# A change to a kernel

A Trainium2 kernel in raw Bass. Each change is traced through the code before it is run; then its result is given, and at the end why.

## The inputs

From the reference program:

~~~python
kernel_name = 'mk_seq_postln_d4_jaxref_r8_d5fde8'
~~~

The reference program's inputs, by name, type and shape:

~~~text
L0_attn_x: float32 [16, 256, 128]
L0_attn_w_down_q: float32 [64, 128]
L0_attn_w_down_kv: float32 [64, 128]
L0_attn_w_up_q: float32 [1024, 64]
L0_attn_w_up_k: float32 [1024, 64]
L0_attn_w_up_v: float32 [1024, 64]
L0_attn_w_out: float32 [128, 1024]
L0_attn_ln_scale: float32 [128]
L0_attn_ln_bias: float32 [128]
L0_ffn_norm_scale: float32 [128]
L0_ffn_w_router: float32 [8, 128]
L0_ffn_w_up: float32 [8, 512, 128]
L0_ffn_w_down: float32 [8, 128, 256]
L1_attn_Wq: float32 [128, 128]
L1_attn_bq: float32 [128]
L1_attn_Wk: float32 [128, 128]
L1_attn_bk: float32 [128]
L1_attn_Wv: float32 [128, 128]
L1_attn_bv: float32 [128]
L1_attn_Wo: float32 [128, 128]
L1_attn_bo: float32 [128]
L1_ffn_centroids: float32 [8, 128]
L1_ffn_routing_bias: float32 [8]
L1_ffn_Wfc_r: float32 [8, 512, 128]
L1_ffn_Wproj_r: float32 [8, 128, 512]
L1_ffn_Wfc_sh: float32 [2, 512, 128]
L1_ffn_Wproj_sh: float32 [2, 128, 512]
L2_attn_Wq: float32 [128, 128]
L2_attn_Wk: float32 [128, 128]
L2_attn_Wv: float32 [128, 128]
L2_attn_Wo: float32 [128, 128]
L2_attn_Wg: float32 [16, 128]
L2_attn_bg: float32 [16]
L2_ffn_router_w: float32 [128, 8]
L2_ffn_router_b: float32 [8]
L2_ffn_w1: float32 [8, 128, 128]
L2_ffn_b1: float32 [8, 128]
L2_ffn_w2: float32 [8, 128, 128]
L2_ffn_b2: float32 [8, 128]
L3_attn_Wq: float32 [128, 128]
L3_attn_bq: float32 [128]
L3_attn_Wk: float32 [128, 128]
L3_attn_bk: float32 [128]
L3_attn_Wv: float32 [128, 128]
L3_attn_bv: float32 [128]
L3_attn_Wa: float32 [16, 128]
L3_attn_ba: float32 [16]
L3_attn_Wb: float32 [16, 128]
L3_attn_bb: float32 [16]
L3_attn_conv_q: float32 [128, 1, 4]
L3_attn_conv_k: float32 [128, 1, 4]
L3_attn_conv_v: float32 [128, 1, 4]
L3_attn_Wo: float32 [128, 128]
L3_attn_bo: float32 [128]
L3_ffn_gate_W: float32 [128, 8]
L3_ffn_W1: float32 [8, 128, 64]
L3_ffn_b1: float32 [8, 64]
L3_ffn_W2: float32 [8, 64, 128]
L3_ffn_b2: float32 [8, 128]
L3_ffn_Ws1: float32 [128, 64]
L3_ffn_bs1: float32 [64]
L3_ffn_Ws2: float32 [64, 128]
L3_ffn_bs2: float32 [128]
L3_ffn_route_scale: float32 []
~~~

## The kernel

This version passes the check below. Parts that the changes do not touch are left out, as marked.

~~~python
from contextlib import ExitStack
import concourse.bass as bass
from concourse import mybir
from concourse.alu_op_type import AluOpType as ALU
F32 = mybir.dt.float32
F16 = mybir.dt.float16
U32 = mybir.dt.uint32
ACT = mybir.ActivationFunctionType
AX_X = mybir.AxisListType.X
P = 128
D = 128
SEQS, SEQ = 16, 256
TOK = SEQS * SEQ
BLK = 512
TPB = BLK // P
NBLK = TOK // BLK
SPB = BLK // SEQ
E = 8
HEADS0, DH0, RANK0 = 16, 64, 64
PAIRS = HEADS0 // 2
UNITS = PAIRS * 2 * SPB
DH = 8
CH0 = 4
CH1 = 4
NSH = 2
CAP = max(int(TOK * 1.25 / E), 4)
STEPS = 8
CPT = 2
TURNS = SEQ // (STEPS * CPT)
NSTEP = STEPS * CPT
LN_EPS = 1e-5
UNIT_FILL = (0, 1, 1, 1)
NORM_FILL = (24, 30, 18, 16, 18, 16)
TURNED_FILL = 4
SCAN_FILL = 14
RMS_EPS = 1e-6
L2_EPS = 1e-6
NEG = -1.0e30
# ... lines 39 to 41 left out
    def __init__(self, sem, per=1):
        self.sem, self.per = sem, per
    def at(self, turn, n=0):
        return turn * self.per + (n + 1)
class Steps:
    def __init__(self, eng, sem, turn, per):
        self.eng, self.sem, self.turn, self.per, self.n = eng, sem, turn, per, 0
    def do(self, instruction):
        instruction.then_inc(self.sem, 1)
        self.n += 1
    def sync(self):
        self.eng.wait_ge(self.sem, self.turn * self.per + self.n)
    def end(self):
        assert self.n == self.per, (self.n, self.per)
def build(nc, t, out):
    with ExitStack() as ctx:
        def sb(name, shape, dt=F32):
            return ctx.enter_context(nc.sbuf_tensor(name, shape, dt))
        def sem(name):
            return ctx.enter_context(nc.semaphore(name))
        ident = sb("ident", [P, P])
        rope_sin = sb("rope_sin", [P, SEQ])
        head_ones = sb("head_ones", [P, P])
        iota8 = sb("iota8", [P, E])
        sel_pair = sb("sel_pair", [E, E // 2, P])
        cols = sb("cols", [P, 24])
        wd0 = sb("wd0", [P, P])
        big1 = sb("big1", [P, CPT * STEPS * SEQS * (DH + 1)])
        wup0 = big1[:, 0:HEADS0 * DH0]
        vo0 = big1[:, HEADS0 * DH0:2 * HEADS0 * DH0].rearrange("p (a m) -> p a m", a=PAIRS)
        rope_cos = big1[:, 2 * HEADS0 * DH0:2 * HEADS0 * DH0 + SEQ]
        gated_keys = [big1[:, h * STEPS * SEQS * (DH + 1):(h + 1) * STEPS * SEQS * (DH + 1)]
                      .rearrange("p (t b e) -> p t b e", t=STEPS, b=SEQS) for h in range(CPT)]
        wr0 = sb("wr0", [P, E])
        big0 = sb("big0", [P, 5 * TOK])
        def parts(o, e, c):
            both = big0[:, o:o + e * c * P].bitcast(F16)
            return [both[:, n * e * c * P:(n + 1) * e * c * P].rearrange("p (e c m) -> p e c m", e=e, c=c)
                    for n in range(2)]
        up0 = parts(0, E, CH0)
        o = E * CH0 * P
        dn0 = parts(o, E, 2)
        o += E * 2 * P
        NE1 = E + NSH
        up1 = parts(o, NE1, CH1)
        o += NE1 * CH1 * P
        dn1 = parts(o, NE1, CH1)
        o += NE1 * CH1 * P
        up0_raw = big0[:, o:o + E * CH0 * P]
        dn0_raw = big0[:, o:o + E * 2 * P]
        assert o + E * CH0 * P <= 5 * TOK
        hist = [big0[:, n * TOK:(n + 1) * TOK] for n in range(5)]
        w1a = sb("w1a", [P, 4, P])
        bo1 = sb("bo1", [P, P])
        wr1 = sb("wr1", [P, E])
        rb1 = sb("rb1", [P, E])
        w2a = sb("w2a", [P, 2, P])
        wv2 = sb("wv2", [P, DH, P])
        wg2 = sb("wg2", [P, P])
        wo2 = sb("wo2", [P, DH, P])
        wr2 = sb("wr2", [P, E])
        rb2 = sb("rb2", [P, E])
        up2 = sb("up2", [P, E, P])
        dn2 = sb("dn2", [P, E, P])
        b1_2 = sb("b1_2", [P, E])
        b2_2 = sb("b2_2", [E, P])
        w3a = sb("w3a", [P, 3, P])
        wab3 = sb("wab3", [P, 2, P])
        conv3 = sb("conv3", [P, 3, 4])
        wo3 = sb("wo3", [P, DH, P])
        wr3 = sb("wr3", [P, E])
        up3 = sb("up3", [P, E // 2, P])
        dn3 = sb("dn3", [P, E // 2, P])
        b1_3 = sb("b1_3", [P, E // 2])
        b2_3 = sb("b2_3", [E + 1, P])
        ws1_3 = sb("ws1_3", [P, 64])
        ws2_3 = sb("ws2_3", [64, P])
        sel_e = sb("sel_e", [P, DH, P])
        LNS, LNB, RMSW, BQ1, BK1, BV1, BG2, BQ3, BK3, BV3, BA3, BB3, BO3, BS3, RS3 = range(15)
        def col(n):
            return cols[:, n:n + 1]
        x_tok = sb("x_tok", [P, TPB, P])
        x_new = sb("x_new", [P, TPB, P])
        x_t = sb("x_t", [P, BLK])
        x_in = sb("x_in", [P, TPB, P])
        x_out = sb("x_out", [P, TPB, P])
        x_parts = x_out[:, :, :].rearrange("p t m -> p (t m)").bitcast(F16)
        x_h, x_l = x_parts[:, 0:BLK], x_parts[:, BLK:2 * BLK]
        keep = sb("keep", [P, TOK // P, P])
        gate2 = sb("gate2", [P, TOK // P, E])
        stats = sb("stats", [P, TPB, 6])
        mv = sb("mv", [P, TPB, 2])
        vare = sb("vare", [P, TPB])
        rstd = sb("rstd", [P, TPB])
        eps_ln = sb("eps_ln", [P, TPB])
        eps_rms = sb("eps_rms", [P, TPB])
        mhalf = sb("mhalf", [P, 8])
        phalf = sb("phalf", [P, 8])
        ones = sb("ones", [P, 1])
        euler = sb("euler", [P, TPB])
        table_scratch = sb("table_scratch", [P, 8])
        gate_scratch = sb("gate_scratch", [P, 1])
        score = sb("score", [P, TPB, E])
        score_r = sb("score_r", [P, TPB, E])
        top8 = sb("top8", [P, TPB, E])
        top8i = sb("top8i", [P, TPB, E], U32)
        top8f = sb("top8f", [P, TPB, 2])
        oh = sb("oh", [P, 2, TPB, E])
        ohs = sb("ohs", [P, 2, TPB, E])
        two = sb("two", [P, 2, TPB])
        dif = sb("dif", [P, TPB])
        wts = sb("wts", [P, 2, TPB])
        gates = sb("gates", [P, TPB, E])
        wides = [sb(f"wide{n}", [P, 2 * BLK]) for n in range(8)]
        room = [wides[n // 2][:, (n % 2) * BLK:(n % 2 + 1) * BLK] for n in range(16)]
        up1_raw = wides[8 - NE1 // 2:]
        keep_f = keep[:, :, :].rearrange("p k m -> p (k m)")
        dn1_raw = [keep_f[:, n * 2 * CH1 * P:(n + 1) * 2 * CH1 * P] for n in range(E // 2)] + [wides[2][:, :]]
        assert len(dn1_raw) == NE1 // 2 and 8 - NE1 // 2 > 2
        ps = [ctx.enter_context(nc.psum_tensor(f"ps{n}", [P, BLK], F32)) for n in range(8)]
        def tiles(ap):
            return ap.rearrange("p (t m) -> p t m", t=TPB)
        def halves(ap):
            return ap.rearrange("p (s q) -> p s q", s=2)
        loaded_x = Count(sem("loaded_x"))
        w_small = sem("w_small")
        w_up = [sem(f"w_up{n}") for n in range(1 + (E + NSH) // 2)]
        w_dn = [sem(f"w_dn{n}") for n in range(1 + (E + NSH) // 2)]
        w_late = sem("w_late")
        consts = sem("consts")
        vo_mm = sem("vo_mm")
        vo_done = sem("vo_done")
        x_taken = Count(sem("x_taken"))
        high_done, split_done, pool_split = sem("high_done"), sem("split_done"), sem("pool_split")
        class Norms:
            def __init__(self, tag, calls, turned):
                self.var = Count(sem(tag + "_var"), calls)
                self.rstd = Count(sem(tag + "_rstd"), calls)
                self.x = Count(sem(tag + "_x"), calls * TPB)
                self.tr = Count(sem(tag + "_tr"), turned)
                self.xt = Count(sem(tag + "_xt"), turned)
        def norm_stats(dve, st, nm, i, c, src):
            for k in range(TPB):
                st.do(dve.bn_stats(stats[:, k, :], src[:, k, :]))
            st.sync()
            st.do(dve.memset(gate_scratch[:, :], 0.0))
            for k in range(TPB):
                last = dve.bn_aggr(mv[:, k, :], stats[:, k, :])
                if k < TPB - 1:
                    st.do(last)
                else:
                    last.then_inc(nm.var.sem, 1)
        def rms_stats(dve, st, nm, i, c, src, sq):
            for k in range(TPB):
                last = dve.tensor_tensor_reduce(out=sq[:, k, :], in0=src[:, k, :], in1=src[:, k, :],
                                                scale=1.0 / D, scalar=0.0, op0=ALU.mult, op1=ALU.add,
                                                accum_out=mv[:, k, 1:2])
                if k < TPB - 1:
                    st.do(last)
                else:
                    last.then_inc(nm.var.sem, 1)
        def norm_rstd(pool, st, nm, i, c, eps):
            pool.wait_ge(nm.var.sem, nm.var.at(i, c))
            st.do(pool.tensor_tensor(vare[:, :], mv[:, :, 1], eps[:, :], ALU.add))
            st.sync()
            pool.tensor_tensor(rstd[:, :], vare[:, :], mhalf[:, 0:TPB], ALU.pow).then_inc(nm.rstd.sem, 1)
        def norm_apply(dve, st, nm, i, c, src, dst, centre=True):
            dve.wait_ge(nm.var.sem, nm.var.at(i, c))
            dve.wait_ge(nm.rstd.sem, nm.rstd.at(i, c))
            for k in range(TPB):
                if centre:
                    last = dve.tensor_scalar(dst[:, k, :], src[:, k, :], mv[:, k, 0:1], rstd[:, k:k + 1],
                                             ALU.subtract, ALU.mult)
                else:
                    last = dve.tensor_scalar(dst[:, k, :], src[:, k, :], rstd[:, k:k + 1], None, ALU.mult)
                last.then_inc(nm.x.sem, 1)
            dve.wait_ge(nm.x.sem, nm.x.at(i, TPB * c + TPB - 1))
        def norm_transpose(pe, nm, i, c, r, src, bank):
            if nm is n1:
                keep_warm(pe, bank, NORM_FILL[r])
            elif nm is n2:
                keep_warm_32(pe, bank, 5)
            else:
                keep_warm_32(pe, ps[3], 5)
            for k in range(TPB):
                pe.wait_ge(nm.x.sem, nm.x.at(i, TPB * c + k))
                last = pe.transpose(bank[:, k * P:(k + 1) * P], src[:, k, :], ident[:, :])
            last.then_inc(nm.tr.sem, 1)
            if nm is n1:
                keep_warm(pe, ps[7], TURNED_FILL)
            else:
                keep_warm_32(pe, ps[7], 1)
        def load_table(act, n, function):
            act.activation(table_scratch[:, n:n + 1], ones[:, :], function)
        def norm_copy(act, nm, i, r, dst, bank, scale=None, bias=None):
            act.wait_ge(nm.tr.sem, nm.tr.at(i, r))
            if scale is None:
                last = act.activation(dst[:, :], bank[:, :], ACT.Copy)
            else:
                last = act.activation(dst[:, :], bank[:, :], ACT.Identity, scale=scale,
                                      bias=0.0 if bias is None else bias)
            last.then_inc(nm.xt.sem, 1)
        def raw_parts():
            flat = lambda v: v.rearrange("p e c m -> p (e c m)")
            yield w_up[0], up0_raw, flat(up0[0]), flat(up0[1])
            for raws, arrived, w in ((up1_raw, w_up[1:], up1), (dn1_raw, w_dn[1:], dn1)):
                for n, raw in enumerate(raws):
                    two_e = slice(2 * n, 2 * n + 2)
                    yield arrived[n], raw[:, :], flat(w[0][:, two_e]), flat(w[1][:, two_e])
            yield w_dn[0], dn0_raw, flat(dn0[0]), flat(dn0[1])
        RAWS, POOL_RAWS = 2 + 2 * (NE1 // 2), 3
        def by_pool(n):
            return 1 <= n <= POOL_RAWS
        def hidden_parts(n):
            both = room[n].bitcast(F16)
            return both[:, 0:BLK], both[:, BLK:2 * BLK]
        def split_down(pe, bank, n, w, first, last_chunk, high, low):
            h_h, h_l = hidden_parts(n)
            pe.wait_ge(*high)
            for k in range(TPB):
                for m in range(2):
                    pe.matmul(bank[:, k * P:(k + 1) * P], h_h[:, k * P:(k + 1) * P], w[m],
                              start=(first and k == 0 and m == 0), stop=False, skip_group_check=True)
            pe.wait_ge(*low)
            for k in range(TPB):
                last = pe.matmul(bank[:, k * P:(k + 1) * P], h_l[:, k * P:(k + 1) * P], w[0],
                                 start=False, stop=last_chunk, skip_group_check=True)
            return last
        def low_1_done(i, n):
            if n < CH1:
                return h1_first.sem, h1_first.at(i, n)
            return h1_l[n % 2].sem, h1_l[n % 2].at(i, (n - CH1) // 2)
        def low_1(eng, i, x, odd):
            for n in range(CH1 * x + odd, CH1 * (x + 1), 2) if x else range(CH1):
                eng.wait_ge(h1.sem, h1.at(i, n))
                high, low = hidden_parts(n % (2 * CH1))
                if n < CH1 * x + 2 and x >= 2:
                    eng.wait_ge(dn1_mm.sem, dn1_mm.at(i, x - 2))
                eng.tensor_tensor(low, room[8 + n % 4][:, :], high, ALU.subtract).then_inc(low_1_done(i, n)[0], 1)
        def high_x(act, i, c):
            act.wait_ge(n1.xt.sem, n1.xt.at(i, 1 if c == 0 else 3))
            act.activation(x_h[:, :], x_t[:, :], ACT.Copy).then_inc(xh.sem, 1)
        def low_x(dve, i, c):
            dve.wait_ge(xh.sem, xh.at(i, c))
            dve.tensor_tensor(x_l[:, :], x_t[:, :], x_h[:, :], ALU.subtract).then_inc(xl.sem, 1)
        def split_mm(pe, bank, w, e, c, i, call, first):
            if first:
                pe.wait_ge(xh.sem, xh.at(i, call))
            pe.matmul(bank[:, :], w[0][:, e, c, :], x_h[:, :], start=True, stop=False)
            pe.matmul(bank[:, :], w[1][:, e, c, :], x_h[:, :], start=False, stop=False)
            if first:
                pe.wait_ge(xl.sem, xl.at(i, call))
            return pe.matmul(bank[:, :], w[0][:, e, c, :], x_l[:, :], start=False, stop=True)
        def keep_warm(pe, bank, count):
            for _ in range(count):
                pe.matmul(bank[:, :], up0[0][:, 0, 0, :], up0[0][:, 0, :, :], start=True, stop=True)
        def keep_warm_32(pe, bank, count):
            for _ in range(count):
                pe.matmul(bank[:, :], ident[:, :], sel_e[:, 0:4, :], start=True, stop=True)
        def router_mm(pe, src_t, w, bank, done):
            for k in range(TPB):
                last = pe.matmul(bank[:, k * E:(k + 1) * E], src_t[:, k * P:(k + 1) * P], w[:, :],
                                 start=True, stop=True)
            last.then_inc(done.sem, 1)
        def top_two(dve, st, src):
            st.sync()
            st.do(dve.memset(gate_scratch[:, :], 0.0))
            for k in range(TPB):
                st.do(dve.max(top8[:, k, :], src[:, k, :]))
            st.sync()
            st.do(dve.memset(gate_scratch[:, :], 0.0))
            for k in range(TPB):
                st.do(dve.max_index(top8i[:, k, :], top8[:, k, :], src[:, k, :]))
            st.sync()
            st.do(dve.tensor_copy(top8f[:, :, :], top8i[:, :, 0:2]))
            st.sync()
            for n in range(2):
                st.do(dve.tensor_tensor(oh[:, n, :, :], iota8[:, :].unsqueeze(1).to_broadcast([P, TPB, E]),
                                        top8f[:, :, n:n + 1].to_broadcast([P, TPB, E]), ALU.is_equal))
        def pick_two(dve, st, src):
            st.sync()
            for n in range(2):
                st.do(dve.tensor_tensor(ohs[:, n, :, :], oh[:, n, :, :], src[:, :, :], ALU.mult))
            st.sync()
            st.do(dve.tensor_reduce(two[:, :, :].rearrange("p n t -> p (n t)"),
                                    ohs[:, :, :, :].rearrange("p n t e -> p (n t) e"), AX_X, ALU.add))
        def soft_two(dve, st, first, second, done):
            st.sync()
            dve.tensor_tensor(dif[:, :], first, second, ALU.subtract).then_inc(done.sem, 1)
        def soft_act(act, i, dif_done, done):
            act.wait_ge(dif_done.sem, dif_done.at(i))
            act.activation(wts[:, 0, :], dif[:, :], ACT.Sigmoid)
            act.activation(wts[:, 1, :], dif[:, :], ACT.Sigmoid, scale=-1.0).then_inc(done.sem, 1)
        def soft_in(dve, st, first, second, done):
            st.sync()
            dve.tensor_tensor(dif[:, :], second, first, ALU.subtract).then_inc(done.sem, 1)
        def soft_pool(pool, i, dif_done, done):
            pool.wait_ge(dif_done.sem, dif_done.at(i))
            pool.tensor_tensor(wts[:, 1, :], euler[:, 0:TPB], dif[:, :], ALU.pow).then_inc(done.sem, 1)
        def soft_out(dve, st, i, done):
            dve.wait_ge(done.sem, done.at(i))
            st.do(dve.tensor_scalar(dif[:, :], wts[:, 1, :], 1.0, None, ALU.add))
            st.sync()
            st.do(dve.reciprocal(wts[:, 0, :], dif[:, :]))
            st.sync()
            st.do(dve.tensor_tensor(wts[:, 1, :], wts[:, 1, :], wts[:, 0, :], ALU.mult))
            st.sync()
        def gate_sum(dve, st, dst):
            for n in range(2):
                st.do(dve.tensor_tensor(ohs[:, n, :, :], oh[:, n, :, :],
                                        wts[:, n, :].unsqueeze(2).to_broadcast([P, TPB, E]), ALU.mult))
            st.sync()
            st.do(dve.tensor_tensor(dst, ohs[:, 0, :, :], ohs[:, 1, :, :], ALU.add))
        def gated_add(dve, st, y, gate, src, dst):
            st.sync()
            for k in range(TPB):
                last = dve.scalar_tensor_tensor(out=dst[:, k, :], in0=y[:, k * P:(k + 1) * P],
                                                scalar=gate[:, k, :], in1=src[:, k, :],
                                                op0=ALU.mult, op1=ALU.add)
                if k < TPB - 1:
                    st.do(last)
            return last
        n1 = Norms("n1", 7, 6)
        xh, xl = Count(sem("xh"), 2), Count(sem("xl"), 2)
        c_mm, c_cp = Count(sem("c_mm")), Count(sem("c_cp"))
        qk_mm = Count(sem("qk_mm"), 2 * PAIRS)
        qk_cp = Count(sem("qk_cp"), 2 * PAIRS)
        qk_cos = Count(sem("qk_cos"), 2 * PAIRS)
        qk_swap = Count(sem("qk_swap"), 2 * PAIRS)
        qk_sin = Count(sem("qk_sin"), 2 * PAIRS)
        qk_rot = Count(sem("qk_rot"), 2 * PAIRS)
        sc_mm = Count(sem("sc_mm"), UNITS)
        sc_max = Count(sem("sc_max"), UNITS)
        pr_exp = Count(sem("pr_exp"), UNITS)
        pr_norm = Count(sem("pr_norm"), UNITS)
        pt_mm = Count(sem("pt_mm"), UNITS)
        pt_cp = Count(sem("pt_cp"), UNITS)
        pv_mm = Count(sem("pv_mm"), UNITS)
        ov_cp = Count(sem("ov_cp"), PAIRS)
        y0_mm = Count(sem("y0_mm"), PAIRS)
        r0_mm, d0, s0 = Count(sem("r0_mm")), Count(sem("d0")), Count(sem("s0"))
        up0_mm = Count(sem("up0_mm"), 2 * E)
        sl0 = Count(sem("sl0"), 2 * E)
        h0 = Count(sem("h0"), 2 * E)
        h0_h, h0_l = Count(sem("h0_h"), 2 * E), Count(sem("h0_l"), 2 * E)
        dn0_mm = Count(sem("dn0_mm"), E)
        acc0 = Count(sem("acc0"), E)
        qkv1_mm = Count(sem("qkv1_mm"), 3)
        qkv1_sq = Count(sem("qkv1_sq"), 2)
        qkv1_f = Count(sem("qkv1_f"), 3)
        qk1, co1_mm, ov1, y1_mm = Count(sem("qk1")), Count(sem("co1_mm")), Count(sem("ov1")), Count(sem("y1_mm"))
        r1_mm, rt1, rsig1 = Count(sem("r1_mm")), Count(sem("rt1")), Count(sem("rsig1"))
        d1, s1 = Count(sem("d1")), Count(sem("s1"))
        up1_mm = Count(sem("up1_mm"), CH1 * NE1)
# ... lines 396 to 426 left out
        fix_mm, fixed, s2_done = sem("fix_mm"), sem("fixed"), sem("s2_done")
# ... lines 428 to 472 left out
        HS = SEQS // 2
# ... lines 474 to 478 left out
        def wide(n):
            return wides[n][:, :].rearrange("p (t b e) -> p t b e", t=STEPS, b=SEQS)
# ... lines 481 to 594 left out
            def per_seq(n, t, g):
                v = hist[n].rearrange("p (b t) -> p b t", b=SEQS)[:, g * HS:(g + 1) * HS, bass.ds(t, 1)]
                return v.to_broadcast([P, HS, DH])
            def read_out(i, n):
                h, k = n // STEPS, n % STEPS
                for g in range(2):
                    last = pool.tensor_tensor(wide(4 + h)[:, k, g * HS:(g + 1) * HS, :],
                                              st3[g][(n + 1) % 2][:, :, 0:DH],
                                              per_seq(0, i * NSTEP + n, g), ALU.mult)
                last.then_inc(read.sem, 1)
            def delta_pool(i):
                for n in range(NSTEP):
                    for g in range(2):
                        pool.wait_ge(state[g].sem, i * NSTEP + (n + 1))
                        pool.tensor_tensor(decayed[g][:, :, :], st3[g][n % 2][:, :, 0:DH],
                                           per_seq(3, i * NSTEP + n, g), ALU.mult).then_inc(decay[g].sem, 1)
                    if n >= 1:
                        read_out(i, n - 1)
                for g in range(2):
                    pool.wait_ge(state[g].sem, i * NSTEP + (NSTEP + 1))
                read_out(i, NSTEP - 1)
# ... lines 616 to 641 left out
                def copy_qk(p, w):
                    n = 2 * p + w
                    act.wait_ge(qk_mm.sem, qk_mm.at(i, n))
                    if n >= 2:
                        act.wait_ge(qk_rot.sem, qk_rot.at(i, n - 2))
                        act.wait_ge(qk_cos.sem, qk_cos.at(i, n - 2))
                    act.activation(qa[w][:, :], ps[w][:, :], ACT.Copy).then_inc(qk_cp.sem, 1)
# ... lines 649 to 708 left out
                def gelu_1(x):
                    for n in range(CH1 * x, CH1 * (x + 1)):
                        act.wait_ge(up1_mm.sem, up1_mm.at(i, n))
                        if x >= 2 and n % CH1 == 0:
                            act.wait_ge(dn1_mm.sem, dn1_mm.at(i, x - 2))
                        if n >= 4:
                            act.wait_ge(*low_1_done(i, n - 4))
                        act.activation(room[8 + n % 4][:, :], ps[n % 4][:, :], ACT.Gelu)
                        act.activation(hidden_parts(n % (2 * CH1))[0], ps[n % 4][:, :],
                                       ACT.Gelu).then_inc(h1.sem, 1)
# ... lines 719 to 766 left out
            def copy_rep(i, h):
                act.wait_ge(rep_mm.sem, rep_mm.at(i, h))
                for g in range(2):
                    for e in range(4):
                        for dst, bank in ((wide(h), ps[g]), (gated_keys[h], ps[2 + g])):
                            act.activation(dst[:, :, :, 4 * g + e],
                                           bank[:, e * P:(e + 1) * P].rearrange("p (b t) -> p t b", b=SEQS),
                                           ACT.Copy)
                bvv = hist[2].rearrange("p (b t) -> p t b", b=SEQS)
                act.activation(gated_keys[h][:, :, :, DH], bvv[:, bass.ds(i * NSTEP + h * STEPS, STEPS), :],
                               ACT.Copy).then_inc(rep_cp.sem, 1)
            def delta_act(i, last):
                for h in range(CPT):
                    if h == 0:
                        copy_rep(i, 1)
                    elif not last:
                        copy_rep(i + 1, 0)
                    act.wait_ge(o3_mm.sem, o3_mm.at(i, h))
                    o3v = hist[0].rearrange("p (b t) -> p b t", b=SEQS)
                    act.activation(o3v[:, :, bass.ds(i * NSTEP + h * STEPS, STEPS)],
                                   ps[4 + h][:, 0:STEPS * SEQS].rearrange("p (b t) -> p b t", b=SEQS),
                                   ACT.Identity, bias=col(BO3)).then_inc(o3.sem, 1)
# ... lines 789 to 809 left out
        def _(pe):
            pe.wait_ge(w_small, 16 * 22)
            for p in range(PAIRS):
                src = (room[1] if p < 4 else room[2])[:, (p % 4) * P:(p % 4 + 1) * P]
                for j in range(2):
                    rows = slice(j * 64, j * 64 + 64)
                    last = pe.matmul(ps[p // 4][rows, (p % 4) * P:(p % 4 + 1) * P],
                                     room[0][rows, p * RANK0:(p + 1) * RANK0], src[rows, :],
                                     start=True, stop=True)
            last.then_inc(vo_mm, 1)
            pe.wait_ge(vo_done, 2)
            pe.wait_ge(split_done, RAWS - POOL_RAWS)
            pe.wait_ge(pool_split, POOL_RAWS)
            with pe.Fori(0, NBLK) as i:
                norm_transpose(pe, n1, i, 0, 0, x_new, ps[6])
                pe.wait_ge(n1.xt.sem, n1.xt.at(i, 0))
                pe.matmul(ps[7][:, :], wd0[:, :], h_t[:, :], start=True, stop=True)
                for k in range(TPB):
                    last = pe.matmul(ps[5][:, k * RANK0:(k + 1) * RANK0], h_t[:, k * P:(k + 1) * P],
                                     wd0[:, RANK0:2 * RANK0], start=True, stop=True)
                last.then_inc(c_mm.sem, 1)
                pe.wait_ge(c_cp.sem, c_cp.at(i))
                def project(p, w):
                    rows = slice(w * 64, w * 64 + 64)
                    if p >= 1:
                        pe.wait_ge(qk_cp.sem, qk_cp.at(i, 2 * (p - 1) + w))
                    pe.matmul(ps[w][:, :], wup0[rows, p * P:(p + 1) * P], c_t[rows, :],
                              start=True, stop=True).then_inc(qk_mm.sem, 1)
                project(0, 0)
                project(0, 1)
                project(1, 0)
                for n in range(UNITS + 6):
                    if n < UNITS:
                        p, j, s = n // 4, (n // 2) % 2, n % 2
                        rows = slice(j * 64, j * 64 + 64)
                        pe.wait_ge(qk_rot.sem, qk_rot.at(i, 2 * p + 1))
                        if n >= 2:
                            pe.wait_ge(pr_exp.sem, pr_exp.at(i, n - 2))
                        q_r, k_r = rot[0][p % 2], rot[1][p % 2]
                        for q in range(2):
                            last = pe.matmul(ps[2 + n % 2][:, q * SEQ:(q + 1) * SEQ],
                                             q_r[rows, s * SEQ + q * P:s * SEQ + (q + 1) * P],
                                             k_r[rows, s * SEQ:(s + 1) * SEQ], start=True, stop=True)
                        last.then_inc(sc_mm.sem, 1)
                    if 0 <= n - 2 < UNITS:
                        m = n - 2
                        if m >= 2:
                            pe.wait_ge(pt_cp.sem, pt_cp.at(i, m - 2))
                        keep_warm(pe, ps[4 + m % 2], UNIT_FILL[n % 4])
                        pe.wait_ge(pr_norm.sem, pr_norm.at(i, m))
                        for kt in range(2):
                            for q in range(2):
                                last = pe.transpose(ps[4 + m % 2][:, kt * SEQ + q * P:kt * SEQ + (q + 1) * P],
                                                    ex[m % 2][:, q * SEQ + kt * P:q * SEQ + (kt + 1) * P],
                                                    ident[:, :])
                        last.then_inc(pt_mm.sem, 1)
                    if 0 <= n - 3 < UNITS:
                        m = n - 3
                        p, j, s = m // 4, (m // 2) % 2, m % 2
                        pe.wait_ge(pt_cp.sem, pt_cp.at(i, m))
                        if m % 4 == 0 and p >= 1:
                            pe.wait_ge(ov_cp.sem, ov_cp.at(i, p - 1))
                        for kt in range(2):
                            last = pe.matmul(ps[6][j * 64:j * 64 + 64, s * SEQ:(s + 1) * SEQ],
                                             ck[:, (2 * s + kt) * RANK0:(2 * s + kt + 1) * RANK0],
                                             pts[m % 2][:, kt * SEQ:(kt + 1) * SEQ],
                                             start=(kt == 0), stop=(kt == 1))
                        last.then_inc(pv_mm.sem, 1)
                    if n % 4 == 0 and n // 4 + 1 < PAIRS:
                        project(n // 4 + 1, 1)
                    if n % 4 == 3 and n // 4 + 2 < PAIRS:
                        project(n // 4 + 2, 0)
                    if n >= 6 and (n - 6) % 4 == 3 and n - 6 < UNITS:
                        p = (n - 6) // 4
                        pe.wait_ge(ov_cp.sem, ov_cp.at(i, p))
                        for k in range(TPB):
                            last = pe.matmul(ps[7][:, k * P:(k + 1) * P], ovs[:, k * P:(k + 1) * P],
                                             vo0[:, p, :], start=(p == 0 and k == 0), stop=(p == PAIRS - 1),
                                             skip_group_check=True)
                        last.then_inc(y0_mm.sem, 1)
                norm_transpose(pe, n1, i, 2, 1, x_new, ps[6])
                pe.wait_ge(n1.xt.sem, n1.xt.at(i, 1))
                router_mm(pe, x_t, wr0, ps[7], r0_mm)
                def up_0(e):
                    for c in range(2):
                        n = 2 * e + c
                        if n >= 2:
                            pe.wait_ge(h0.sem, h0.at(i, n - 2))
                        for g in range(2):
                            last = split_mm(pe, ps[2 * c + g], up0, e, 2 * g + c, i, 0, n == 0 and g == 0)
                        last.then_inc(up0_mm.sem, 1)
                up_0(0)
                for e in range(E):
                    if e + 1 < E:
                        up_0(e + 1)
                    if e >= 2:
                        pe.wait_ge(acc0.sem, acc0.at(i, e - 2))
                    for c in range(2):
                        n = 2 * e + c
                        last = split_down(pe, ps[4 + e % 2], 2 + n % 4, [w[:, e, c, :] for w in dn0],
                                          c == 0, c == 1, (h0_h.sem, h0_h.at(i, n)), (h0_l.sem, h0_l.at(i, n)))
                    last.then_inc(dn0_mm.sem, 1)
                norm_transpose(pe, n1, i, 3, 2, x_tok, ps[6])
                pe.wait_ge(n1.xt.sem, n1.xt.at(i, 2))
                for w in range(3):
                    pe.matmul(ps[w][:, :], w1a[:, w, :], x_t[:, :], start=True, stop=True).then_inc(qkv1_mm.sem, 1)
                pe.wait_ge(qk1.sem, qk1.at(i))
                pe.matmul(ps[3][:, :], head_ones[:, :], room[0][:, :], start=True, stop=True).then_inc(co1_mm.sem, 1)
                pe.wait_ge(ov1.sem, ov1.at(i))
                for k in range(TPB):
                    last = pe.matmul(ps[4][:, k * P:(k + 1) * P], room[5][:, k * P:(k + 1) * P], w1a[:, 3, :],
                                     start=True, stop=True)
                last.then_inc(y1_mm.sem, 1)
                norm_transpose(pe, n1, i, 4, 3, x_tok, ps[6])
                pe.wait_ge(n1.xt.sem, n1.xt.at(i, 3))
                router_mm(pe, x_t, wr1, ps[7], r1_mm)
                def up_1(x):
                    for c in range(CH1):
                        n = CH1 * x + c
                        if n >= CH1:
                            pe.wait_ge(h1.sem, h1.at(i, n - CH1))
                        split_mm(pe, ps[n % 4], up1, x, c, i, 1, n == 0).then_inc(up1_mm.sem, 1)
                up_1(0)
                for x in range(NE1):
                    if x + 1 < NE1:
                        up_1(x + 1)
                    o = max(x - 1, 0)
                    if o >= 2 and x >= 2:
                        pe.wait_ge(acc1.sem, acc1.at(i, o - 2))
                    for c in range(CH1):
                        n = CH1 * x + c
                        last = split_down(pe, ps[4 + o % 2], n % (2 * CH1), [w[:, x, c, :] for w in dn1],
                                          c == 0 and x != 1, c == CH1 - 1,
                                          (h1.sem, h1.at(i, n)), low_1_done(i, n))
                    last.then_inc(dn1_mm.sem, 1)
                norm_transpose(pe, n1, i, 5, 4, x_tok, ps[6])
                pe.wait_ge(n1.xt.sem, n1.xt.at(i, 4))
                for w, wt in enumerate((w2a[:, 0, :], w2a[:, 1, :], wg2[:, :])):
                    pe.matmul(ps[w][:, :], wt, x_t[:, :], start=True, stop=True).then_inc(qk2_mm.sem, 1)
                def value_2(j):
                    if j >= 2:
                        pe.wait_ge(kv2.sem, kv2.at(i, j - 2))
                    pe.matmul(ps[3 + j % 2][:, :], wv2[:, j, :], x_t[:, :], start=True, stop=True).then_inc(v2_mm.sem, 1)
                value_2(0)
                value_2(1)
                for j in range(DH):
                    if j + 2 < DH:
                        value_2(j + 2)
                    if j == 0:
                        keep_warm(pe, ps[7], SCAN_FILL)
                    pe.wait_ge(qs2.sem, qs2.at(i, j))
                    for k in range(TPB):
                        last = pe.matmul(ps[7][:, k * P:(k + 1) * P], room[9 + j % 2][:, k * P:(k + 1) * P],
                                         wo2[:, j, :], start=(j == 0 and k == 0), stop=(j == DH - 1),
                                         skip_group_check=True)
                    last.then_inc(y2_mm.sem, 1)
                norm_transpose(pe, n1, i, 6, 5, x_tok, ps[6])
                pe.wait_ge(n1.xt.sem, n1.xt.at(i, 5))
                router_mm(pe, x_t, wr2, ps[7], r2_mm)
            pe.wait_ge(s2_done, 1)
            for n in range(2):
                last = pe.matmul(ps[0][0:E, n:n + 1], load2[:, n, :], ones[:, :], start=True, stop=True)
            last.then_inc(fix_mm, 1)
            pe.wait_ge(w_late, 16 * 17)
            with pe.Fori(0, NBLK) as i:
                def turn_2(e):
                    pe.wait_ge(xm2.sem, xm2.at(i, e))
                    if e >= 2:
                        pe.wait_ge(xm2_cp.sem, xm2_cp.at(i, e - 2))
                    for k in range(TPB):
                        last = pe.transpose(ps[6 + e % 2][:, k * P:(k + 1) * P],
                                            room[e % 2][:, k * P:(k + 1) * P], ident[:, :])
                    last.then_inc(xm2_mm.sem, 1)
                turn_2(0)
                for k in range(TPB):
                    last = pe.transpose(ps[4][0:E, k * P:(k + 1) * P], gates[:, k, :], ident[:, :])
                last.then_inc(gt2_mm.sem, 1)
                for e in range(E + 1):
                    if e + 1 < E:
                        turn_2(e + 1)
                    if e == 1:
                        pe.wait_ge(gt2.sem, gt2.at(i))
                        for k in range(TPB):
                            last = pe.matmul(ps[5][:, k * P:(k + 1) * P], gt[0:E, k * P:(k + 1) * P],
                                             b2_2[:, :], start=True, stop=True)
                        last.then_inc(bias2_mm.sem, 1)
                    if e < E:
                        pe.wait_ge(xm2_cp.sem, xm2_cp.at(i, e))
                        if e >= 2:
                            pe.wait_ge(h2.sem, h2.at(i, e - 2))
                        pe.matmul(ps[e % 2][:, :], up2[:, e, :], room[2 + e % 2][:, :],
                                  start=True, stop=True).then_inc(up2_mm.sem, 1)
                    if e >= 1:
                        m = e - 1
                        pe.wait_ge(h2.sem, h2.at(i, m))
                        if m >= 2:
                            pe.wait_ge(acc2.sem, acc2.at(i, m - 2))
                        for k in range(TPB):
                            last = pe.matmul(ps[2 + m % 2][:, k * P:(k + 1) * P],
                                             room[4 + m % 2][:, k * P:(k + 1) * P], dn2[:, m, :],
                                             start=True, stop=True)
                        last.then_inc(dn2_mm.sem, 1)
                norm_transpose(pe, n2, i, 0, 0, x_tok, ps[6])
                pe.wait_ge(n2.xt.sem, n2.xt.at(i))
                for w in range(5):
                    wt = w3a[:, w, :] if w < 3 else wab3[:, w - 3, :]
                    pe.matmul(ps[w][:, :], wt, x_t[:, :], start=True, stop=True).then_inc(pre3_mm.sem, 1)
                pe.wait_ge(sq3.sem, sq3.at(i))
                for w in range(2):
                    for k in range(TPB):
                        last = pe.matmul(ps[5][:, w * TPB + k:w * TPB + k + 1],
                                         room[6 + w][:, k * P:(k + 1) * P], ones[:, :], start=True, stop=True)
                last.then_inc(ss3_mm.sem, 1)
                pe.wait_ge(rn3.sem, rn3.at(i))
                for w in range(2):
                    for k in range(TPB):
                        n = w * TPB + k
                        last = pe.matmul(ps[6 + w][:, k * P:(k + 1) * P], rn[:, n:n + 1].to_broadcast([P, P]),
                                         ident[:, :], start=True, stop=True)
                    last.then_inc(rb3_mm.sem, 1)
            def replicate(i, h, first):
                if first:
                    pe.wait_ge(taken3.sem, NBLK)
                else:
                    pe.wait_ge(rep_cp.sem, i * CPT + h)
                for n, src in enumerate((hist[1], hist[4])):
                    kv = src.rearrange("p (b t) -> p b t", b=SEQS)[:, :, bass.ds(i * NSTEP + h * STEPS, STEPS)]
                    for e in range(DH):
                        last = pe.matmul(ps[2 * n + e // 4][:, (e % 4) * P:(e % 4 + 1) * P], sel_e[:, e, :], kv,
                                         start=True, stop=True)
                last.then_inc(rep_mm.sem, 1)
            def project_3(i, h):
                pe.wait_ge(read.sem, read.at(i, STEPS * (h + 1) - 1))
                for e in range(DH):
                    last = pe.matmul(ps[4 + h][:, 0:STEPS * SEQS], wo3[:, e, :],
                                     wide(4 + h)[:, :, :, e].rearrange("p t b -> p b t"),
                                     start=(e == 0), stop=(e == DH - 1))
                last.then_inc(o3_mm.sem, 1)
            def delta_pe(i, last):
                replicate(i, 1, False)
                project_3(i, 0)
                if not last:
                    replicate(i + 1, 0, False)
                project_3(i, 1)
            replicate(0, 0, True)
            with pe.Fori(0, TURNS - 1) as i:
                delta_pe(i, False)
            delta_pe(TURNS - 1, True)
            with pe.Fori(0, NBLK) as i:
                pe.wait_ge(o3_st.sem, o3_st.at(i))
                for k in range(TPB):
                    last = pe.transpose(ps[6][:, k * P:(k + 1) * P], room[0][:, k * P:(k + 1) * P], ident[:, :])
                last.then_inc(o3_tr.sem, 1)
                norm_transpose(pe, n4, i, 0, 0, x_tok, ps[6])
                pe.wait_ge(n4.xt.sem, n4.xt.at(i))
                router_mm(pe, x_t, wr3, ps[7], r3_mm)
                for p in range(E // 2 + 1):
                    if p >= 2:
                        pe.wait_ge(h3.sem, h3.at(i, p - 2))
                    if p < E // 2:
                        last = pe.matmul(ps[p % 2][:, :], up3[:, p, :], x_t[:, :], start=True, stop=True)
                    else:
                        last = pe.matmul(ps[p % 2][0:64, :], ws1_3[:, :], x_t[:, :], start=True, stop=True)
                    last.then_inc(up3_mm.sem, 1)
                pe.wait_ge(g3.sem, g3.at(i))
                for k in range(TPB):
                    last = pe.transpose(ps[4][0:E, k * P:(k + 1) * P], gates[:, k, :], ident[:, :])
                last.then_inc(gt3_mm.sem, 1)
                pe.wait_ge(gt3.sem, gt3.at(i))
                def gate_rows(p):
                    if p >= 2:
                        pe.wait_ge(hg3.sem, hg3.at(i, p - 2))
                    pe.matmul(ps[2 + p % 2][:, :], sel_pair[:, p, :], gt[0:E, :],
                              start=True, stop=True).then_inc(gb3_mm.sem, 1)
                gate_rows(0)
                gate_rows(1)
                pe.wait_ge(h3.sem, h3.at(i, E // 2))
                for k in range(TPB):
                    pe.matmul(ps[5][:, k * P:(k + 1) * P], gt[0:E + 1, k * P:(k + 1) * P], b2_3[:, :],
                              start=(k == 0), stop=False, skip_group_check=True)
                for k in range(TPB):
                    last = pe.matmul(ps[5][:, k * P:(k + 1) * P], room[5][0:64, k * P:(k + 1) * P],
                                     ws2_3[:, :], start=False, stop=False, skip_group_check=True)
                last.then_inc(dn3_mm.sem, 1)
                for p in range(E // 2):
                    pe.wait_ge(hg3.sem, hg3.at(i, p))
                    if p + 2 < E // 2:
                        gate_rows(p + 2)
                    for k in range(TPB):
                        last = pe.matmul(ps[5][:, k * P:(k + 1) * P], room[6 + p][:, k * P:(k + 1) * P],
                                         dn3[:, p, :], start=False, stop=(p == E // 2 - 1),
                                         skip_group_check=True)
                    last.then_inc(dn3_mm.sem, 1)
        @block.vector
        def _(dve):
            swap = [n ^ 1 for n in range(32)]
            dve.wait_ge(w_small, 16 * 22)
            dve.wait_ge(consts, 12)
            for n, (_, raw, high, low) in enumerate(raw_parts()):
                if not by_pool(n):
                    dve.wait_ge(high_done, n + 1)
                    dve.tensor_tensor(low, raw, high, ALU.subtract).then_inc(split_done, 1)
            dve.wait_ge(split_done, RAWS - POOL_RAWS)
            dve.wait_ge(pool_split, POOL_RAWS)
            x_tf, x_nf, x_if = (v[:, :, :].rearrange("p k m -> p (k m)") for v in (x_tok, x_new, x_in))
            with dve.Fori(0, NBLK) as i:
                st = Steps(dve, vstep, i, VPER1)
                dve.wait_ge(loaded_x.sem, i * 16 + 16)
                norm_stats(dve, st, n1, i, 0, x_in)
                norm_apply(dve, st, n1, i, 0, x_in, x_new)
                def swapped(p, w):
                    n = 2 * p + w
                    dve.wait_ge(qk_cp.sem, qk_cp.at(i, n))
                    if n >= 2:
                        dve.wait_ge(qk_rot.sem, qk_rot.at(i, n - 2))
                    st.sync()
                    st.do(dve.memset(gate_scratch[:, :], 0.0))
                    dve.stream_shuffle(sinm[w][:, :], qa[w][:, :], swap).then_inc(qk_swap.sem, 1)
                def rotate(p, w):
                    n = 2 * p + w
                    dve.wait_ge(qk_cos.sem, qk_cos.at(i, n))
                    dve.wait_ge(qk_sin.sem, qk_sin.at(i, n))
                    if p >= 2:
                        dve.wait_ge(sc_mm.sem, sc_mm.at(i, 4 * (p - 2) + 3))
                    dve.tensor_tensor(rot[w][p % 2][:, :], sinm[w][:, :], cosm[w][:, :],
                                      ALU.add).then_inc(qk_rot.sem, 1)
                for w in range(2):
                    swapped(0, w)
                for w in range(2):
                    dve.wait_ge(qk_swap.sem, qk_swap.at(i, w))
                    dve.tensor_tensor(halves(sinm[w][:, :]), halves(sinm[w][:, :]),
                                      rope_sin[:, :].unsqueeze(1).to_broadcast([P, SPB, SEQ]),
                                      ALU.mult).then_inc(qk_sin.sem, 1)
                for w in range(2):
                    rotate(0, w)
                for n in range(UNITS + 1):
                    if n < UNITS:
                        dve.wait_ge(sc_mm.sem, sc_mm.at(i, n))
                        if n >= 4:
                            dve.wait_ge(pr_exp.sem, pr_exp.at(i, n - 4))
                        st.do(dve.tensor_reduce(mx[:, n % 4, :], halves(ps[2 + n % 2][:, :]), AX_X, ALU.max))
                        st.sync()
                        dve.tensor_scalar(nmx[:, n % 4, :], mx[:, n % 4, :], -float(DH0) ** -0.5, None,
                                          ALU.mult).then_inc(sc_max.sem, 1)
# ... lines 1154 to 1181 left out
                def gated_hidden(e):
                    for c in range(2):
                        n = 2 * e + c
                        dve.wait_ge(sl0.sem, sl0.at(i, n))
                        if n >= 4:
                            dve.wait_ge(h0_h.sem, h0_h.at(i, n - 4))
                            dve.wait_ge(h0_l.sem, h0_l.at(i, n - 4))
                        dve.tensor_tensor(room[8 + n % 4][:, :], ps[2 * c][:, :], room[n % 2][:, :],
                                          ALU.mult).then_inc(h0.sem, 1)
# ... lines 1191 to 1261 left out
                def key_value(j):
                    dve.wait_ge(v2_mm.sem, v2_mm.at(i, j))
                    if j >= 2:
                        dve.wait_ge(sc2.sem, sc2.at(i, j - 2))
                    dve.tensor_tensor(room[11 + j % 2][:, :], ps[3 + j % 2][:, :], room[2][:, :],
                                      ALU.mult).then_inc(kv2.sem, 1)
# ... lines 1268 to 1428 left out
def rope_tables():
    import numpy as np
    inv = 1.0 / 10000.0 ** (np.arange(0, DH0, 2, dtype=np.float32) / DH0)
    freqs = np.outer(np.arange(SEQ, dtype=np.float32), inv)
    cos = np.concatenate([np.cos(freqs), np.cos(freqs)], -1)[:, ::2]
    sin = np.concatenate([np.sin(freqs), np.sin(freqs)], -1)[:, ::2]
    cos_rows = np.repeat(cos.T, 2, axis=0)
    sin_rows = np.repeat(sin.T, 2, axis=0)
    sin_rows[0::2] *= -1.0
    return (np.tile(cos_rows, (2, 1)).astype(np.float32), np.tile(sin_rows, (2, 1)).astype(np.float32))
def kernel(**inputs):
# ... lines 1440 to 1444 left out
    def rows(v):
        return np.broadcast_to(v, (P,) + v.shape)
    def column(v):
        return np.broadcast_to(v.reshape(-1, 1), (v.size, 1)) if v.size == P else rows(v.reshape(1))
# ... lines 1449 to 1505 left out
    for name, v in a.items():
# ... lines 1507 to 1510 left out
        t[name] = nc.dram_tensor("in_" + name, v.shape, F32, kind="ExternalInput").ap()
    out = nc.dram_tensor("out", (SEQS, SEQ, D), F32, kind="ExternalOutput").ap()
# ... lines 1513 to 1515 left out
~~~

## The check

Each version is built for the chip and then run in the instruction-level simulator with its race detector on. The run must end, and the outputs must be finite and agree with the reference within bounds. A version can fail by a data race, a semaphore race, a deadlock, NaN or inf, wrong values, a read of memory that it has not written, or a refusal by the build. The simulator fills memory that was never written with NaN and refuses most reads of bytes that still belong to an earlier tile.

## Change 1, to the kernel above

~~~diff
--- before.py
+++ after.py
@@ -222,7 +222,7 @@
             elif nm is n2:
                 keep_warm_32(pe, bank, 5)
             else:
-                keep_warm_32(pe, ps[3], 5)
+                keep_warm_32(pe, ps[3], 9)
             for k in range(TPB):
                 pe.wait_ge(nm.x.sem, nm.x.at(i, TPB * c + k))
                 last = pe.transpose(bank[:, k * P:(k + 1) * P], src[:, k, :], ident[:, :])
@@ -980,6 +980,7 @@
                         last = pe.transpose(ps[6 + e % 2][:, k * P:(k + 1) * P],
                                             room[e % 2][:, k * P:(k + 1) * P], ident[:, :])
                     last.then_inc(xm2_mm.sem, 1)
+                keep_warm_32(pe, ps[0], 4)
                 turn_2(0)
                 for k in range(TPB):
                     last = pe.transpose(ps[4][0:E, k * P:(k + 1) * P], gates[:, k, :], ident[:, :])
~~~

### Trace

1. Hunk 1, in `norm_transpose`: the `else` branch, reached with `nm` neither n1 nor n2 (so n4), raises the warm-up matmuls on `ps[3]` from 5 to 9. Operands are `ident` and `sel_e[:, 0:4, :]`. Hunk 2, in the second PE `Fori(0, NBLK)` body: four warm-up matmuls into `ps[0]`, full [128, 512], placed between the definition of `turn_2` and `turn_2(0)`. No semaphore, tag or index changes in either.

2. Operand legality. `ident` is [128, 128] F32, and `sel_e[:, 0:4, :]` is 4·128 = 512 columns F32. The output is one bank of 512 fp32, and each matmul has `start=True, stop=True`. The same call already runs in this loop through n2 with `bank` = `ps[6]`, after the same `pe.wait_ge(w_late, 16 * 17)`. The added call also comes after that wait, so `ident` and `sel_e` are as well written for it as for n2.

3. Hunk 1, turns i ≥ 1: could `ps[3]` still be read? Its last PE writes in a turn are `gate_rows(1)` and `gate_rows(3)`, p % 2 = 1. The final loop runs `pe.wait_ge(hg3.sem, hg3.at(i, p))` for p = 0..3, so the consumer of `gate_rows(3)` has finished before turn i ends. The next turn's nine matmuls find the bank free.

4. Hunk 1, turn 0: the preceding users of `ps[3]` are `replicate` (banks 2 and 3 for n = 1) and `copy_rep`. `delta_pe(TURNS - 1, True)` calls `project_3(i, 1)` last, and PE then waits `o3_st.at(0)`. In ACT's order `copy_rep(i, 1)` precedes the `o3` evacuations that feed the stored output. The four extra matmuls follow the five existing ones with no different engine wait between, so they meet no reader the first one did not already follow.

5. Hunk 2, turn i ≥ 1: what last used `ps[0]`? In turn i−1, `pe.matmul(ps[w][:, :], wt, x_t ...)` with w = 0 writes the first projection. PE then waits `sq3.at(i)` and `rn3.at(i)` before the `rb3` matmuls. The square in room[6] needs a value that comes from that projection, so `sq3` plausibly covers the read. The evacuating lines are left out, so this stays a likely closure only.

6. Hunk 2, turn 0: the lines just before the loop are `pe.wait_ge(s2_done, 1)`, then for n = 0, 1 `pe.matmul(ps[0][0:E, n:n + 1], load2[:, n, :], ones[:, :], ...)`, then `last.then_inc(fix_mm, 1)`, then `pe.wait_ge(w_late, 16 * 17)`. The result occupies partitions 0..7, columns 0 and 1 of `ps[0]`. Another engine must read it: PE cannot read PSUM, and `fix_mm` exists to signal it, with a semaphore `fixed` beside it.

7. Does PE wait for that reader before the new write? Between `then_inc(fix_mm, 1)` and the added call only `w_late` is waited for, and it counts 17 DMAs at 16 each. No PE wait on `fixed` appears in the wholly printed PE stretch. Previously the first `ps[0]` write of this loop was `pe.matmul(ps[e % 2] ...)` at e = 0, after `xm2.at(0, 0)` inside `turn_2(0)` and `xm2_cp.at(0, 0)`. Those waits stood between the reader and the overwrite; the added call precedes both.

8. Following it: `fix_mm` becomes 1 when the second small matmul completes. If `w_late` is already 272, PE starts at once on `ps[0]`, all partitions and 512 columns, overwriting the two sums while the reader is just starting. The Trainium skill's PSUM page states that a TensorE write and a ScalarE or VectorE access to one bank × quadrant at once is a collision, to be guarded by semaphore. Nothing visible orders them even if timing separates them.

9. Could `w_late` itself follow the reader? The late-load issue lines are left out; its printed candidate targets, such as `up2` and `dn2`, have buffers of their own and show no need to wait for `fixed`. This is the one escape.

10. Weighing: hunk 1 is harmless. Hunk 2 in turn 0 writes `ps[0]` with no visible order against the reader of the `fix_mm` sums. A race detector would meet that before any wrong value reaches the output. The forecast is a data race on `ps[0]`, with the hidden `w_late` issue as the remaining doubt.

Verdict before the run: it fails with a data race (chance of passing: 10 in 100).

### Result

The version failed with a data race.

~~~text
PsumBankConflict: PSUM bank conflict (core 0): DVE READ(ps0) and the earlier PE WRITE(ps0) both use PSUM bank 0, partitions 0-31, and nothing orders them: the earlier instruction is PE instruction #11766 and engine DVE is only synchronized with PE instructions through #11762.
Prior Instruction I-4616 :  PE Matmult out=[dt.float32@ps0_set:[[512, 128], [1, 512]]] in=[dt.float32@sel_e_set:[[1024, 128], [1, 512]], dt.float32@ident_set:[[128, 128], [1, 128]]] start_tensor_calc=True stop_tensor_calc=True tile_size=(128, 128) tile_position=(0, 0) 
Current Instruction I-6589 : DVE TensorTensor wait:S[fix_mm]>=1 out=[dt.float32@gate2_set:[[256, 8], [1, 2]]] in=[dt.float32@gate2_set:[[256, 8], [1, 2]], dt.float32@ps0_set:[[512, 8], [1, 2]]] op=AluOpType.add  update:S[fixed]++1
~~~

## Trying a fix

Steps 6 to 8 found it: DVE I-6589, released by `fix_mm`, reads `ps0`; PE I-4616, #11766, is unordered beyond #11762. A repair can take a bank whose readers PE already follows: `ps[5]`, freed by `rn3` each turn, needs no new wait.

~~~diff
--- before.py
+++ after.py
@@ -981,5 +981,5 @@
                                             room[e % 2][:, k * P:(k + 1) * P], ident[:, :])
                     last.then_inc(xm2_mm.sem, 1)
-                keep_warm_32(pe, ps[0], 4)
+                keep_warm_32(pe, ps[5], 4)
                 turn_2(0)
                 for k in range(TPB):
~~~

The sums in `ps[0]` again meet no PE write before the `xm2_cp` wait. On later turns `ps[5]` last held the `ss3` sums, and `rn3` needs them read. On turn 0 its last contents are expert output for o = 7, likely read before the x_tok norms that PE waited for. `bias2` restarts the bank afterwards in PE order. The left-out evacuation lines are the main doubt. Chance of passing: 90 in 100.

The patched version passed the check.

The run confirms that the bank was the fault and `ps[5]` is free on the tested path; the patched version was not run on a chip. It cures the fault: nothing overwrites the `fix_mm` sums early, all four matmuls stay before `turn_2(0)`, and no wait is added. That `rn3` and the norms cover the readers of `ps[5]` rests on left-out lines. Hunk 1 was not tested alone.

## Why change 1 failed

The rule comes from the message and agrees with the Trainium skill's PSUM page: two engines' accesses to one bank × quadrant need an order between them. Before the change, the waits for `xm2.at(0, 0)` and `xm2_cp.at(0, 0)` likely gave it; their producers are left out. On a chip, depending on timing, the add could take warm-up products or the accesses could collide, with an error and wrong data.

The trace in hindsight. The cause was right. Steps 6 and 7 decided it, and the reader that step 6 inferred is the DVE add. Step 9's doubt is settled: `w_late` does not order PE behind that reader. Step 5 rested on left-out evacuation lines and marked itself so; the runs do not settle it for `ps[0]`, since the patched version no longer warms that bank. Step 4's closure of the nine `ps[3]` matmuls is in line with the patched version, which keeps them and passes.

To carry over. When warm-up matmuls are added at the top of a loop, check the code just before the loop for a result still unread in the chosen PSUM bank, and whether the waits that protected it come only after the new position.
